# A change to a kernel

A Trainium2 kernel in raw Bass. Each change is traced through the code before it is run; then its result is given, and at the end why.

## The inputs

From the reference program:

~~~python
kernel_name = 'mk_xattn_ffn_d1_seqx_r4_7411a9'
~~~

The reference program's inputs, by name, type and shape:

~~~text
x: float32 [2, 512, 256]
ctx_1024: float32 [2, 1024, 256]
L0_xattn_cos: float32 [1024, 32]
L0_xattn_sin: float32 [1024, 32]
L0_xattn_ln_lat_g: float32 [256]
L0_xattn_ln_lat_b: float32 [256]
L0_xattn_ln_ctx_g: float32 [256]
L0_xattn_ln_ctx_b: float32 [256]
L0_xattn_Wq: float32 [256, 1024]
L0_xattn_Wkv: float32 [256, 2048]
L0_xattn_Wo: float32 [1024, 256]
L0_xattn_bo: float32 [256]
L0_ffn_wg: float32 [256, 8]
L0_ffn_W: float32 [8, 256, 256]
L0_ffn_b: float32 [8, 256]
~~~

## The kernel

This version passes the check below. Parts that the changes do not touch are left out, as marked.

~~~python
import concourse.bass as bass
from concourse import mybir
from concourse.alu_op_type import AluOpType as ALU
from contextlib import ExitStack
import math
FP32 = mybir.dt.float32
FP32R = mybir.dt.float32r
BF16 = mybir.dt.bfloat16
ACT = mybir.ActivationFunctionType
AX = mybir.AxisListType
PART = 128
BANK = 512
HEADS, DHEAD = 16, 64
EPS = 1e-5
CLIP = 11.0
SCALE = DHEAD ** -0.5
E_MIN, E_MAX = math.exp(-CLIP), math.exp(CLIP)
def xattn_moe_kernel(nc, x, ctx_1024, cos, sin, lat_g, lat_b, ctx_g, ctx_b, Wq, Wkv, Wo, bo, wg, W, b, out):
    BATCH, N, DIM = x.shape
    S = ctx_1024.shape[1]
    E = wg.shape[1]
    INNER = HEADS * DHEAD
    KT = DIM // PART
    NT = BATCH * N // PART
    NTB = N // PART
    ST = S // PART
    STA = BATCH * ST
    PAIRS = HEADS // 2
    PW = 2 * DHEAD
    PIECES = ST // 2
    CAP = BATCH * N // E
    assert BATCH == 2 and N == BANK and PW == PART and DIM == 256 and ST == 8
    x_v = x.rearrange("b (t p) d -> p (b t) d", p=PART)
    out_v = out.rearrange("b (t p) d -> p (b t) d", p=PART)
    ctx_v = ctx_1024.rearrange("b (t p) d -> p (b t) d", p=PART)
# ... lines 36 to 43 left out
    with es:
        def sb(name, shape, dt=FP32):
            return es.enter_context(nc.sbuf_tensor(name, shape, dt))
        def over(name, shape, place):
            return nc.alloc_sbuf_tensor_at(name, shape, FP32, offset=place)
        def sem(name):
            return es.enter_context(nc.semaphore(name))
        x_sb = sb("x_sb", [PART, NT, DIM])
        ctx_space = -(-nc.sbuf_base // 32) * 32
        ctxT_h = sb("ctxT_h", [PART, KT, STA * PART], FP32R)
        ctxT_l = sb("ctxT_l", [PART, KT, STA * PART], FP32R)
        x_space = -(-nc.sbuf_base // 32) * 32
        xT_h = sb("xT_h", [PART, KT, BATCH * N], FP32R)
        xT_l = sb("xT_l", [PART, KT, BATCH * N], FP32R)
# ... lines 58 to 62 left out
        P_SLOTS = 4
# ... lines 64 to 66 left out
        sinT = sb("sinT", [PART, ST, 2, 2, DHEAD // 2])
# ... lines 68 to 74 left out
        k_rot = sb("k_rot", [PART, 2, 2 * PW])
        k_nat = sb("k_nat", [PART, 2, 4, 2, DHEAD], FP32R)
# ... lines 77 to 85 left out
        lng = sb("lng", [PART, 4, KT])
        bo_b = sb("bo_b", [PART, DIM])
        wg_sb = sb("wg_sb", [PART, KT, E])
        b_sb = sb("b_sb", [E, DIM])
        GR = STA + NT
        bn = sb("bn", [PART, GR, 6])
        mv = sb("mv", [PART, GR, 2])
        var = sb("var", [PART, GR])
        std = sb("std", [PART, GR])
# ... lines 95 to 112 left out
        ctx_n = attn_T[:, 0:4, :].rearrange("p a (t d) -> p (a t) d", d=DIM)
        x_n = probs[:, :, :, :].rearrange("p a h (t d) -> p (a h t) d", d=DIM)[:, 0:NT, :]
        full = psum_acc[:, :, :].rearrange("p b (c n) -> p (b c) n", n=BANK)
        WT = over("WT", [PART, KT, E, DIM], ctx_space)
# ... lines 117 to 123 left out
        psum = es.enter_context(nc.psum_tensor("psum", [PART, 8, BANK], FP32))
        scores = [psum[:, 0:2, :], psum[:, 2:4, :]]
        PROJ = (4, 5)
        o_ps = psum[:, 6, :]
        den_ps = psum[:, 7, :]
        scratch = nc.dram_tensor("rden_scratch", [BATCH, 2 * N], FP32, kind="Internal").ap()
        x_loaded, ctx_loaded, consts_loaded = sem("x_loaded"), sem("ctx_loaded"), sem("consts_loaded")
        cs_loaded, tail_loaded, consts_made = sem("cs_loaded"), sem("tail_loaded"), sem("consts_made")
        dve_step = sem("dve_step")
        pool_step = sem("pool_step")
        var_ready, std_ready = sem("var_ready"), sem("std_ready")
        ctx_normed, x_normed = sem("ctx_normed"), sem("x_normed")
        turned, turned_high, turned_low = sem("turned"), sem("turned_high"), sem("turned_low")
        w_turned, w_copied = sem("w_turned"), sem("w_copied")
        w_loaded, w_high, w_split = sem("w_loaded"), sem("w_high"), sem("w_split")
        kv_done, kt_done, q_done = sem("kv_done"), sem("kt_done"), sem("q_done")
        v_copied, kt_copied, q_copied, q_split = sem("v_copied"), sem("kt_copied"), sem("q_copied"), sem("q_split")
        rope_terms, rope_sums, k_ready = sem("rope_terms"), sem("rope_sums"), sem("k_ready")
        s_done, exp_done, clipped, summed = sem("s_done"), sem("exp_done"), sem("clipped"), sem("summed")
        av_done, o_copied, den_done, den_copied = sem("av_done"), sem("o_copied"), sem("den_done"), sem("den_copied")
        den_turned, rden_made, rden_stored = sem("den_turned"), sem("rden_made"), sem("rden_stored")
# ... lines 145 to 151 left out
        ffn_done, ffn_added, out_stored = sem("ffn_done"), sem("ffn_added"), sem("out_stored")
        UNITS = 2 * PAIRS
        last_unit = UNITS - 1
        TURNS = 4 * BATCH * KT // 2 + BATCH * KT
        CTX_TURNS = BATCH * KT * (ST // 4)
        def above_zero(value):
            return not isinstance(value, int) or value > 0
        def turn_group(g):
            if g < CTX_TURNS:
                t4, k = divmod(g, KT)
                cols = slice(4 * t4 * PART, (4 * t4 + 4) * PART)
                return ctx_n, 4 * t4, k, ctxT_h[:, k, cols], ctxT_l[:, k, cols], 2
            t4, k = divmod(g - CTX_TURNS, KT)
            cols = slice(4 * t4 * PART, (4 * t4 + 4) * PART)
            return x_n, 4 * t4, k, xT_h[:, k, cols], xT_l[:, k, cols], 0
        def kv_bank(p):
            return 0 if p == 0 else 1
        block = es.enter_context(nc.Block())
        @block.sync
        def _(sp):
            sp.dma_start(x_sb[:, :, :], x_v).then_inc(x_loaded, 16)
            for h in range(4):
                sp.dma_start(ctx_n[:, 4 * h:4 * h + 4, :], ctx_v[:, 4 * h:4 * h + 4, :]).then_inc(ctx_loaded, 16)
            def count(value):
                return value if isinstance(value, int) else sp.snap(sp.to_reg(value))
            sp.dma_start(w_raw[:, :, 0, :], Wq_v[:, :, 0:PW]).then_inc(w_loaded, 16)
            for c in range(2):
                sp.dma_start(w_raw[:, :, 1 + c, :], Wkv_v[:, :, c, 0:PW]).then_inc(w_loaded, 16)
            for h in range(2):
                sp.dma_start(cosT[:, :, h, 0, :], cos_v).then_inc(cs_loaded, 16)
                sp.dma_start(cosT[:, :, h, 1, :], cos_v).then_inc(cs_loaded, 16)
                sp.dma_start(sinT[:, :, h, 0, :], sin_v).then_inc(cs_loaded, 16)
                sp.dma_start(sinT[:, :, h, 1, :], sin_v).then_inc(cs_loaded, 16)
            sp.dma_start(wo_sb[:, :, :], Wo_v).then_inc(tail_loaded, 16)
            sp.dma_start(wg_sb[:, :, :], wg_v).then_inc(tail_loaded, 16)
            sp.dma_start(b_sb[:, :], b).then_inc(tail_loaded, 16)
            def sum_counts(u):
                return count(u - 1), count(u + 1), count(16 * (u + 1))
            def spread_sums(counts, b_):
                before, done, stored = counts
                sp.wait_ge(den_copied, done)
                for h in range(2):
                    sp.dma_start(den_t[64 * h:64 * h + 64, b_, :], den_sb[32 * h:32 * h + 1, b_, :]).then_inc(den_turned, 16)
                sp.wait_ge(rden_made, done)
                sp.dma_start(scratch[b_, :].rearrange("(p c) -> p c", c=8), rden_t[:, b_, :]).then_inc(rden_stored, 16)
                sp.wait_ge(rden_stored, stored)
                if above_zero(before):
                    sp.wait_ge(heads_normed, before)
                for h in range(2):
                    sp.dma_start(rden_b[64 * h:64 * h + 64, b_, :],
                                 scratch[b_:b_ + 1, h * N:(h + 1) * N].broadcast_to([64, N])).then_inc(rden_spread, 16)
            def iteration(i, first=False):
                if not first:
                    sums_1 = sum_counts(2 * i - 1)
                sums_0 = sum_counts(2 * i)
                if not first:
                    spread_sums(sums_1, 1)
                spread_sums(sums_0, 0)
            iteration(0, first=True)
            with sp.Fori(1, PAIRS - 1) as i:
                iteration(i)
            spread_sums(sum_counts(last_unit - 2), 1)
            sp.wait_ge(kv_done, PIECES * UNITS)
            sp.dma_start(W_nat[:, :, :], W_v).then_inc(tail_loaded, 16)
            spread_sums(sum_counts(last_unit - 1), 0)
            spread_sums(sum_counts(last_unit), 1)
            for g in range(BATCH):
                sp.wait_ge(ffn_added, (g + 1) * NTB * E)
                sp.dma_start(out_v[:, g * NTB:(g + 1) * NTB, :], acc[:, g * NTB:(g + 1) * NTB, :]).then_inc(out_stored, 16)
            sp.wait_ge(out_stored, 16 * BATCH)
        @block.gpsimd
        def _(pool):
            steps = [0]
            def then(ins):
                steps[0] += 1
                ins.then_inc(pool_step, 1)
                pool.wait_ge(pool_step, steps[0])
            then(nc.gpsimd.memset(ident[:, :], 0.0))
            nc.gpsimd.affine_select(out=ident[:, :], in_=ident[:, :], compare_op=ALU.not_equal, fill=1.0, base=0,
                                    pattern=[[-1, PART]], channel_multiplier=1).then_inc(consts_made, 1)
            nc.gpsimd.memset(ones[:, :], 1.0).then_inc(consts_made, 1)
            with nc.allow_non_contiguous_dma(reason="256 values each"):
                for n, v in enumerate((lat_g, lat_b, ctx_g, ctx_b)):
                    pool.dma_start(lng[:, n, :], v.rearrange("(k p) -> p k", p=PART)).then_inc(consts_loaded, 16)
            pool.dma_start(bo_b[:, :], bo.rearrange("(o n) -> o n", o=1).broadcast_to([PART, DIM])).then_inc(consts_loaded, 16)
            one = ones[:, 0:1].unsqueeze(2).unsqueeze(3)
            def split_pair(i):
                pool.wait_ge(w_loaded, 48 * (i + 1))
                if above_zero(4 * i):
                    pool.wait_ge(q_done, 4 * i)
                raw_q = w_raw[:, :, 0, :].rearrange("p k (h d) -> p k h d", h=2)
                nc.gpsimd.tensor_tensor(wkv_h[:, :, :, :], w_raw[:, :, 1:3, :], one.broadcast_to([PART, KT, 2, PW]),
                                        ALU.mult).then_inc(w_high, 1)
                for c in range(2):
                    nc.gpsimd.tensor_copy(wq_h[:, :, :, c, :], raw_q).then_inc(w_high, 1)
                pool.wait_ge(w_high, 3 * (i + 1))
                nc.gpsimd.tensor_tensor(wkv_l[:, :, :, :], w_raw[:, :, 1:3, :], wkv_h[:, :, :, :].bitcast(FP32),
                                        ALU.subtract).then_inc(w_split, 1)
                for c in range(2):
                    nc.gpsimd.tensor_tensor(wq_l[:, :, :, c, :], raw_q, wq_h[:, :, :, c, :].bitcast(FP32),
                                            ALU.subtract).then_inc(w_split, 1)
            pool.wait_ge(consts_made, 2)
            split_pair(0)
            nc.gpsimd.memset(ones_b[:, :], 1.0).then_inc(consts_made, 1)
            then(nc.gpsimd.memset(upper_b[:, :], 0.0))
            nc.gpsimd.affine_select(out=upper_b[:, :], in_=upper_b[:, :], compare_op=ALU.is_ge, fill=1.0, base=0,
                                    pattern=[[-1, PART]], channel_multiplier=1).then_inc(consts_made, 1)
            for e in range(E):
                last = nc.gpsimd.memset(rank_w[:, e:e + 1], float(E - e))
            last.then_inc(consts_made, 1)
            pool.wait_ge(x_normed, 2)
            pool.wait_ge(consts_loaded, 80)
            for t in range(NT):
                last = nc.gpsimd.tensor_tensor(x_sb[:, t, :], x_sb[:, t, :], bo_b[:, :], ALU.add)
            last.then_inc(bias_added, 1)
            split_pair(1)
            with pool.Fori(2, PAIRS) as i:
                split_pair(i)
        @block.scalar
        def _(act):
            act.wait_ge(var_ready, 1)
            nc.scalar.activation(std[:, :], var[:, :], ACT.Sqrt).then_inc(std_ready, 1)
            act.wait_ge(var_ready, 2)
            nc.scalar.activation(std[:, 0:NT], var[:, 0:NT], ACT.Sqrt).then_inc(std_ready, 1)
            act.wait_ge(consts_loaded, 80)
            for g in range(TURNS):
                _, _, k, high, _, c = turn_group(g)
                act.wait_ge(turned, g + 1)
                if g >= 4:
                    act.wait_ge(turned_low, g - 3)
                for dst in (full[:, g % 4, :], high):
                    nc.scalar.activation(dst, psum[:, g % 8, :], ACT.Identity, scale=lng[:, c, k:k + 1],
                                         bias=lng[:, c + 1, k:k + 1]).then_inc(turned_high, 1)
            def copy_w(g):
                ep, k = divmod(g, KT)
                act.wait_ge(w_turned, g + 1)
                nc.scalar.copy(WT[:, k, 2 * ep:2 * ep + 2, :],
                               psum[:, PROJ[g % 2], :].rearrange("p (e f) -> p e f", e=2)).then_inc(w_copied, 1)
            def copy_v(w, bw, p):
                act.wait_ge(kv_done, PIECES * w + p + 1)
                nc.scalar.copy(v_sb[:, bw, 2 * p:2 * p + 2, :],
                               psum[:, PROJ[kv_bank(p)], 2 * PW:4 * PW].rearrange("p (t n) -> p t n", t=2)).then_inc(v_copied, 1)
            def copy_kt(w, bw, p):
                act.wait_ge(kt_done, PIECES * w + p + 1)
                nc.scalar.copy(k_stack[:, bw, :, 2 * p * PART:(2 * p + 2) * PART],
                               psum[:, PROJ[0], :].rearrange("p (h s) -> p h s", h=2)).then_inc(kt_copied, 1)
            def copy_q(w, bw, h):
                act.wait_ge(q_done, 2 * w + h + 1)
                nc.scalar.copy(q_high[:, bw, h, :], psum[:, PROJ[1], :]).then_inc(q_copied, 1)
            def copy_o(u, b_):
                act.wait_ge(av_done, ST * (u + 1))
                if above_zero(u - 1):
                    act.wait_ge(heads_normed, u - 1)
                nc.scalar.copy(o_raw[:, b_, :], o_ps).then_inc(o_copied, 1)
            def copy_den(u, b_):
                act.wait_ge(den_done, u + 1)
                if above_zero(u - 1):
                    act.wait_ge(den_turned, 32 * (u - 1))
                nc.scalar.copy(den_sb[:, b_, :], den_ps[0:64, :]).then_inc(den_copied, 1)
            def load_pair(i):
                cols = bass.ds(i * PW, PW)
                act.wait_ge(w_split, 3 * i)
                act.dma_start(w_raw[:, :, 0, :], Wq_v[:, :, cols]).then_inc(w_loaded, 16)
                for c in range(2):
                    act.dma_start(w_raw[:, :, 1 + c, :], Wkv_v[:, :, c, cols]).then_inc(w_loaded, 16)
            def unit(u, b_, before=True, after=True, load=None):
                w, bw = u + 1, 1 - b_
                for j in range(ST):
                    if j == 1 and load is not None:
                        load_pair(load)
                    c = ST * u + j
                    act.wait_ge(s_done, c + 1)
                    if above_zero(c - P_SLOTS + 1):
                        act.wait_ge(av_done, c - P_SLOTS + 1)
                        jp = (j - P_SLOTS) % ST
                        act.wait_ge(summed, (ST - 1) * (u if j >= P_SLOTS else u - 1) + max(jp, 1))
                    nc.scalar.activation(probs[:, j % P_SLOTS, :, :], scores[j % 2], ACT.Exp, scale=SCALE).then_inc(exp_done, 1)
                    if before and j == 0:
                        copy_o(u - 1, bw)
                    if before and j == 1:
                        copy_den(u - 1, bw)
                    if after:
                        if j < PIECES:
                            copy_v(w, bw, j)
                        if 2 <= j < 2 + PIECES:
                            copy_kt(w, bw, j - 2)
                        if 4 <= j < 6:
                            copy_q(w, bw, j - 4)
                    else:
                        copy_w(j)
            for p in range(PIECES):
                copy_v(0, 0, p)
                copy_kt(0, 0, p)
            for h in range(2):
                copy_q(0, 0, h)
            unit(0, 0, before=False, load=1)
            unit(1, 1)
            with act.Fori(1, PAIRS - 1) as i:
# ... lines 350 to 354 left out
            copy_den(last_unit, 1)
            for g in range(BATCH):
                ts = slice(g * NTB, (g + 1) * NTB)
                act.wait_ge(var_ready, 3 + g)
                nc.scalar.activation(std[:, ts], var[:, ts], ACT.Sqrt).then_inc(std_ready, 1)
                for k in range(KT):
                    act.wait_ge(x1_turned, KT * g + k + 1)
                    nc.scalar.copy(x_1T[:, k, g * N:(g + 1) * N], psum[:, 6 + k, :]).then_inc(x1T_copied, 1)
                act.wait_ge(shifted_made, g + 1)
                nc.scalar.activation(expd[:, ts, :], shifted[:, ts, :], ACT.Exp).then_inc(expd_made, 1)
                act.wait_ge(weight_turned, g + 1)
                nc.scalar.copy(weight_T[:, g * N:(g + 1) * N], psum[0:E, 4, :]).then_inc(weightT_copied, 1)
        @block.vector
        def _(dve):
            steps = [0]
            def then(ins):
                steps[0] += 1
                ins.then_inc(dve_step, 1)
                dve.wait_ge(dve_step, steps[0])
            def inverse_std(sl, ready):
                dve.wait_ge(std_ready, ready)
                then(nc.vector.reciprocal(rs_a[:, sl], std[:, sl]))
                then(nc.vector.tensor_tensor(rs_b[:, sl], rs_a[:, sl], rs_a[:, sl], ALU.mult))
                then(nc.vector.tensor_tensor(rs_b[:, sl], rs_b[:, sl], var[:, sl], ALU.mult))
                then(nc.vector.tensor_scalar(rs_b[:, sl], rs_b[:, sl], -0.5, 1.5, ALU.mult, ALU.add))
                then(nc.vector.tensor_tensor(rstd[:, sl], rs_a[:, sl], rs_b[:, sl], ALU.mult))
            def stats(tiles, at):
                for t in range(tiles.shape[1]):
                    last = nc.vector.bn_stats(bn[:, at + t, :], tiles[:, t, :])
                then(last)
                for t in range(tiles.shape[1]):
                    last = nc.vector.bn_aggr(mv[:, at + t, :], bn[:, at + t, :])
                then(last)
            def add_eps(sl):
                nc.vector.tensor_scalar(var[:, sl], mv[:, sl, 1], EPS, None, ALU.add).then_inc(var_ready, 1)
            def normalise(dst, src, t, at):
                return nc.vector.tensor_scalar(dst[:, t, :], src[:, t, :], mv[:, at + t, 0:1], rstd[:, at + t:at + t + 1],
                                               ALU.subtract, ALU.mult)
            dve.wait_ge(x_loaded, 16)
            stats(x_sb, 0)
            dve.wait_ge(ctx_loaded, 64)
            stats(ctx_n, NT)
            add_eps(slice(0, GR))
            inverse_std(slice(0, GR), 1)
            for t in range(NT):
                last = normalise(x_n, x_sb, t, 0)
            then(last)
            stats(x_n, 0)
            add_eps(slice(0, NT))
            for t in range(STA):
                normalise(ctx_n, ctx_n, t, NT).then_inc(ctx_normed, 1)
            inverse_std(slice(0, NT), 2)
            for t in range(NT):
                last = normalise(x_n, x_n, t, 0)
            last.then_inc(x_normed, 2)
            dve.wait_ge(cs_loaded, 128)
            then(nc.vector.tensor_scalar(sinT[:, :, :, 0, :], sinT[:, :, :, 0, :], -1.0, None, ALU.mult))
            for g in range(TURNS):
                _, _, _, high, low, _ = turn_group(g)
                dve.wait_ge(turned_high, 2 * (g + 1))
                nc.vector.tensor_tensor(low, full[:, g % 4, :], high.bitcast(FP32), ALU.subtract).then_inc(turned_low, 1)
            def rope(w, p):
                t = PIECES * w + p
                src = psum[:, PROJ[kv_bank(p)], 0:2 * PW].rearrange("p (a f c) -> p a f c", f=2, c=DHEAD // 2)
                cosv = cosT[:, 2 * p:2 * p + 2, :, :, :].rearrange("p t h f c -> p (t h) f c")
                sinv = sinT[:, 2 * p:2 * p + 2, :, :, :].rearrange("p t h f c -> p (t h) f c")
                a, bb, kr = rope_a[:, p % 2, :], rope_b[:, p % 2, :], k_rot[:, p % 2, :]
                a4 = a.rearrange("p (a f c) -> p a f c", f=2, c=DHEAD // 2)
                b4 = bb.rearrange("p (a f c) -> p a f c", f=2, c=DHEAD // 2)
                dve.wait_ge(v_copied, t + 1)
                nc.vector.tensor_tensor(a4, src, cosv, ALU.mult).then_inc(rope_terms, 1)
                nc.vector.tensor_tensor(b4, src[:, :, ::-1, :], sinv, ALU.mult).then_inc(rope_terms, 1)
                dve.wait_ge(rope_terms, 2 * (t + 1))
                if above_zero(t - 1):
                    dve.wait_ge(kt_done, t - 1)
                high = k_nat[:, p % 2, :, 0, :]
                nc.vector.tensor_tensor(high, a.rearrange("p (a d) -> p a d", a=4), bb.rearrange("p (a d) -> p a d", a=4),
                                        ALU.add).then_inc(rope_sums, 1)
                nc.vector.tensor_tensor(kr, a, bb, ALU.add).then_inc(rope_sums, 1)
                dve.wait_ge(rope_sums, 2 * (t + 1))
                nc.vector.tensor_tensor(k_nat[:, p % 2, :, 1, :], kr.rearrange("p (a d) -> p a d", a=4), high.bitcast(FP32),
                                        ALU.subtract).then_inc(k_ready, 1)
            def split_q(w, bw, h):
                dve.wait_ge(q_copied, 2 * w + h + 1)
                nc.vector.tensor_tensor(q_low[:, bw, h, :], psum[:, PROJ[1], :], q_high[:, bw, h, :].bitcast(FP32),
                                        ALU.subtract).then_inc(q_split, 1)
            def invert_sums(u, b_):
                dve.wait_ge(den_turned, 32 * (u + 1))
                if above_zero(u - 1):
                    dve.wait_ge(rden_stored, 16 * (u - 1))
                nc.vector.reciprocal(rden_t[:, b_, :], den_t[:, b_, :]).then_inc(rden_made, 1)
            def norm_heads(i, u, b_):
                dve.wait_ge(rden_spread, 32 * (u + 1))
                dve.wait_ge(o_copied, u + 1)
                dst = attn_T[:, bass.ds(i, 1), b_ * N:(b_ + 1) * N].rearrange("p o n -> p (o n)")
                nc.vector.tensor_tensor(dst, o_raw[:, b_, :], rden_b[:, b_, :], ALU.mult).then_inc(heads_normed, 1)
            def unit(i, u, b_, before=1, after=True):
                w, bw = u + 1, 1 - b_
                for j in range(ST):
                    c = ST * u + j
                    chunk = probs[:, j % P_SLOTS, :, :].rearrange("p h n -> p (h n)")
                    dve.wait_ge(exp_done, c + 1)
                    nc.vector.tensor_scalar(chunk, chunk, E_MIN, E_MAX, ALU.max, ALU.min).then_inc(clipped, 1)
                    if j >= 1:
                        dve.wait_ge(clipped, c + 1)
                        if j == 1 and before >= 2:
                            dve.wait_ge(den_done, u - 1)
                        if j >= 2:
                            dve.wait_ge(summed, (ST - 1) * u + j - 1)
                        prev = probs[:, 0, :, :].rearrange("p h n -> p (h n)") if j == 1 else psum_acc[:, b_, :]
                        nc.vector.tensor_tensor(psum_acc[:, b_, :], prev, chunk, ALU.add).then_inc(summed, 1)
                    if j == 1 and before >= 2:
                        norm_heads(i - 1, u - 2, b_)
                    if after and j < PIECES:
                        rope(w, j)
                    if j == 4 and before >= 1:
                        invert_sums(u - 1, bw)
                    if after and 4 <= j < 6:
                        split_q(w, bw, j - 4)
            for p in range(PIECES):
                rope(0, p)
            for h in range(2):
                split_q(0, 0, h)
            unit(0, 0, 0, before=0)
            unit(0, 1, 1, before=1)
            with dve.Fori(1, PAIRS - 1) as i:
# ... lines 481 to 487 left out
            for g in range(BATCH):
# ... lines 489 to 491 left out
                for n, t in enumerate(tiles):
# ... lines 493 to 495 left out
                    last.then_inc(x1_made, 1)
                dve.wait_ge(x1_made, (g + 1) * NTB)
                stats(x_1[:, ts, :], g * NTB)
                add_eps(ts)
                inverse_std(ts, 3 + g)
                for t in tiles:
                    normalise(x_1n, x_1, t, 0).then_inc(x1n_made, 1)
                dve.wait_ge(logits_done, g + 1)
                then(nc.vector.tensor_copy(logit[:, ts, :], psum[:, 4, 0:NTB * E].rearrange("p (t e) -> p t e", e=E)))
                then(nc.vector.reduce_max(lmax[:, ts], logit[:, ts, :], AX.X))
                nc.vector.tensor_tensor(shifted[:, ts, :], logit[:, ts, :], lmax[:, ts].unsqueeze(2).broadcast_to([PART, NTB, E]),
                                        ALU.subtract).then_inc(shifted_made, 1)
                dve.wait_ge(shifted_made, g + 1)
                then(nc.vector.scalar_tensor_tensor(out=first[:, ts, :], in0=shifted[:, ts, :], scalar=0.0,
# ... lines 510 to 512 left out
                then(nc.vector.tensor_tensor(mask[:, ts, :], first[:, ts, :], fmax[:, ts].unsqueeze(2).broadcast_to([PART, NTB, E]),
                                             ALU.is_equal))
                nc.vector.tensor_copy(mask_b[:, ts, :], mask[:, ts, :]).then_inc(mask_made, 1)
                dve.wait_ge(expd_made, g + 1)
                then(nc.vector.reduce_sum(esum[:, ts], expd[:, ts, :], AX.X))
# ... lines 518 to 522 left out
                nc.vector.tensor_tensor(weight[:, ts, :], weight[:, ts, :], gate[:, ts].unsqueeze(2).broadcast_to([PART, NTB, E]),
                                        ALU.mult).then_inc(weight_made, 1)
                dve.wait_ge(weight_made, g + 1)
                for n, t in enumerate(tiles):
# ... lines 527 to 529 left out
                    for e in range(E):
# ... lines 531 to 533 left out
                        nc.vector.scalar_tensor_tensor(out=acc[:, t, :], in0=psum[:, e // 2, (e % 2) * DIM:(e % 2 + 1) * DIM],
                                                       scalar=weight[:, t, e:e + 1], in1=acc[:, t, :],
                                                       op0=ALU.mult, op1=ALU.add).then_inc(ffn_added, 1)
        @block.tensor
        def _(pe):
            pe.wait_ge(consts_made, 2)
            for g in range(TURNS):
                src, t0, k, _, _, _ = turn_group(g)
                if g >= 8:
                    pe.wait_ge(turned_high, 2 * (g - 7))
                if g < CTX_TURNS:
                    pe.wait_ge(ctx_normed, t0 + 4)
                else:
                    pe.wait_ge(x_normed, 2)
                for n in range(4):
                    last = nc.tensor.transpose(psum[:, g % 8, n * PART:(n + 1) * PART],
                                               src[:, t0 + n, k * PART:(k + 1) * PART], ident[:, :])
                last.then_inc(turned, 1)
            pe.wait_ge(turned_high, 2 * TURNS)
            pe.wait_ge(turned_low, TURNS)
            def project_kv(i, w, bw, p):
                if p == 0:
                    pe.wait_ge(w_split, 3 * (i + 1))
                    if above_zero(PIECES * w):
                        pe.wait_ge(kt_copied, PIECES * w)
                elif p == 1:
                    if above_zero(2 * w):
                        pe.wait_ge(q_split, 2 * w)
                else:
                    pe.wait_ge(rope_terms, 2 * (PIECES * w + p))
                bank = psum[:, PROJ[kv_bank(p)], :].rearrange("p (c t n) -> p c t n", c=2, t=2)
                for t in range(2):
                    cols = slice((bw * ST + 2 * p + t) * PART, (bw * ST + 2 * p + t + 1) * PART)
                    terms = [(a, w_) for k in range(KT) for a, w_ in
                             ((ctxT_h[:, k, cols], wkv_h[:, k, :, :]), (ctxT_h[:, k, cols], wkv_l[:, k, :, :]),
                              (ctxT_l[:, k, cols], wkv_h[:, k, :, :]))]
                    for n, (a, w_) in enumerate(terms):
                        last = nc.tensor.matmul(bank[:, :, t, :], a, w_, start=(n == 0), stop=(n == len(terms) - 1))
                last.then_inc(kv_done, 1)
            def turn_keys(w, p):
                pe.wait_ge(k_ready, PIECES * w + p + 1)
                if p > 0:
                    pe.wait_ge(kt_copied, PIECES * w + p)
                for h in range(2):
                    for t in range(2):
                        last = nc.tensor.transpose(psum[:, PROJ[0], (2 * h + t) * PART:(2 * h + t + 1) * PART],
                                                   k_nat[:, p % 2, 2 * t + h, :, :].rearrange("p a d -> p (a d)").bitcast(FP32),
                                                   ident[:, :])
                last.then_inc(kt_done, 1)
# ... lines 583 to 607 left out
            def weigh_values(u, b_, j):
                if j == 0:
                    pe.wait_ge(v_copied, PIECES * (u + 1))
                    if above_zero(u):
                        pe.wait_ge(o_copied, u)
                pe.wait_ge(clipped, ST * u + j + 1)
                for h in range(2):
                    last = nc.tensor.matmul(o_ps[64 * h:64 * h + 64, :], v_sb[:, b_, j, h * DHEAD:(h + 1) * DHEAD],
                                            probs[:, j % P_SLOTS, h, :], start=(j == 0), stop=(j == ST - 1))
                last.then_inc(av_done, 1)
            def sum_probs(u, b_):
                pe.wait_ge(summed, (ST - 1) * (u + 1))
                if above_zero(u):
                    pe.wait_ge(den_copied, u)
                for h in range(2):
                    last = nc.tensor.matmul(den_ps[32 * h:32 * h + 32, :], ones[:, :], psum_acc[:, b_, h * N:(h + 1) * N],
                                            start=True, stop=True)
                last.then_inc(den_done, 1)
            def turn_w(g):
                ep, k = divmod(g, KT)
                if g >= 2:
                    pe.wait_ge(w_copied, g - 1)
                for n in range(4):
                    last = nc.tensor.transpose(psum[:, PROJ[g % 2], n * PART:(n + 1) * PART],
                                               W_nat[:, 4 * ep + n, k * PART:(k + 1) * PART], ident[:, :])
                last.then_inc(w_turned, 1)
            def unit(i, u, b_, before=True, after=True):
                w, bw, iw = u + 1, 1 - b_, i + b_
                for j in range(ST):
                    if j < ST - 1:
                        score(u, b_, j + 1)
                    elif after:
                        score(w, bw, 0)
                    if before and j == 1:
                        sum_probs(u - 1, bw)
                    if after:
                        if 2 <= j < 2 + PIECES:
                            turn_keys(w, j - 2)
                        if j < PIECES:
                            project_kv(iw, w, bw, j)
                        if 4 <= j < 6:
                            project_q(w, bw, j - 4)
                    else:
                        if j == 0:
                            pe.wait_ge(tail_loaded, 64)
                        turn_w(j)
                    weigh_values(u, b_, j)
            project_kv(0, 0, 0, 0)
            project_kv(0, 0, 0, 1)
            for p in range(2, PIECES):
                turn_keys(0, p - 2)
                project_kv(0, 0, 0, p)
            for h in range(2):
                turn_keys(0, h + 2)
                project_q(0, 0, h)
            score(0, 0, 0)
            unit(0, 0, 0, before=False)
            unit(0, 1, 1)
            with pe.Fori(1, PAIRS - 1) as i:
                unit(i, 2 * i, 0)
                unit(i, 2 * i + 1, 1)
            unit(PAIRS - 1, last_unit - 1, 0)
            unit(PAIRS - 1, last_unit, 1, after=False)
            sum_probs(last_unit, 1)
            for g in range(BATCH):
                ts = slice(g * NTB, (g + 1) * NTB)
                tiles = range(g * NTB, (g + 1) * NTB)
                pe.wait_ge(heads_normed, last_unit + g)
                if g == 0:
                    pe.wait_ge(w_copied, E)
                else:
                    pe.wait_ge(weightT_copied, g)
                for n, t in enumerate(tiles):
# ... lines 681 to 684 left out
                    last.then_inc(wo_done, 1)
                pe.wait_ge(x1n_made, (g + 1) * NTB)
                if g:
                    pe.wait_ge(ffn_added, g * NTB * E)
                for k in range(KT):
                    for n, t in enumerate(tiles):
# ... lines 691 to 726 left out
_INS = ['x', 'ctx_1024', 'L0_xattn_cos', 'L0_xattn_sin', 'L0_xattn_ln_lat_g', 'L0_xattn_ln_lat_b', 'L0_xattn_ln_ctx_g',
        'L0_xattn_ln_ctx_b', 'L0_xattn_Wq', 'L0_xattn_Wkv', 'L0_xattn_Wo', 'L0_xattn_bo', 'L0_ffn_wg', 'L0_ffn_W', 'L0_ffn_b']
_OUTS = [((2, 512, 256), 'float32')]
def kernel(**inputs):
# ... lines 731 to 736 left out
    for name in _INS:
        a = _np.ascontiguousarray(inputs[name])
        arrays[f"in_{name}_dram"] = a
        args.append(nc.dram_tensor(f"in_{name}_dram", a.shape, _mybir.dt.from_np(a.dtype), kind="ExternalInput").ap())
    for i, (shape, dtype) in enumerate(_OUTS):
        dt = _mybir.dt.from_np(_np.dtype(dtype))
        args.append(nc.dram_tensor(f"out_{i}_dram", shape, dt, kind="ExternalOutput").ap())
# ... lines 744 to 747 left out
~~~

## The check

Each version is built for the chip and then run in the instruction-level simulator with its race detector on. The run must end, and the outputs must be finite and agree with the reference within bounds. A version can fail by a data race, a semaphore race, a deadlock, NaN or inf, wrong values, a read of memory that it has not written, or a refusal by the build. The simulator fills memory that was never written with NaN and refuses most reads of bytes that still belong to an earlier tile. The race detector takes semaphore waits and drains, with what follows from them, as order. Queue order serves between TensorE's matmuls and transposes, except in the row-tile case below; on another engine it does not order a compute instruction's write after an earlier compute instruction's read, whatever the distance. It also counts as data races, when nothing orders them, two engines on one PSUM bank and 32-partition quadrant, reads included; two matmuls from different row tiles of one tiling mode into one bank and quadrant; and two Pool instructions in which different Q7 cores both read or both write the same 16 partitions, the cores being counted from each operand's start partition. A wait on an engine's compute instruction covers its earlier compute instructions. Most reads of SBUF or PSUM bytes last written under another tensor's name are refused, padding included.

## Change 1, to the kernel above

~~~diff
--- before.py
+++ after.py
@@ -87,7 +87,7 @@
         bo_b = sb("bo_b", [PART, DIM])
         wg_sb = sb("wg_sb", [PART, KT, E])
         b_sb = sb("b_sb", [E, DIM])
-        GR = STA + NT
+        GR = NTB + ST
         bn = sb("bn", [PART, GR, 6])
         mv = sb("mv", [PART, GR, 2])
         var = sb("var", [PART, GR])
@@ -127,18 +127,20 @@
         o_ps = psum[:, 6, :]
         den_ps = psum[:, 7, :]
         scratch = nc.dram_tensor("rden_scratch", [BATCH, 2 * N], FP32, kind="Internal").ap()
-        x_loaded, ctx_loaded, consts_loaded = sem("x_loaded"), sem("ctx_loaded"), sem("consts_loaded")
+        x_loaded = [sem(f"x_loaded_{half}") for half in range(BATCH)]
+        ctx_loaded = [sem(f"ctx_loaded_{half}") for half in range(BATCH)]
+        consts_loaded = sem("consts_loaded")
         cs_loaded, tail_loaded, consts_made = sem("cs_loaded"), sem("tail_loaded"), sem("consts_made")
         dve_step = sem("dve_step")
         pool_step = sem("pool_step")
         var_ready, std_ready = sem("var_ready"), sem("std_ready")
         ctx_normed, x_normed = sem("ctx_normed"), sem("x_normed")
-        turned, turned_high, turned_low = sem("turned"), sem("turned_high"), sem("turned_low")
+        turned, turned_full, turned_high, turned_low = sem("turned"), sem("turned_full"), sem("turned_high"), sem("turned_low")
         w_turned, w_copied = sem("w_turned"), sem("w_copied")
         w_loaded, w_high, w_split = sem("w_loaded"), sem("w_high"), sem("w_split")
         kv_done, kt_done, q_done = sem("kv_done"), sem("kt_done"), sem("q_done")
         v_copied, kt_copied, q_copied, q_split = sem("v_copied"), sem("kt_copied"), sem("q_copied"), sem("q_split")
-        rope_terms, rope_sums, k_ready = sem("rope_terms"), sem("rope_sums"), sem("k_ready")
+        rope_terms, k_summed, k_high, k_ready = sem("rope_terms"), sem("k_summed"), sem("k_high"), sem("k_ready")
         s_done, exp_done, clipped, summed = sem("s_done"), sem("exp_done"), sem("clipped"), sem("summed")
         av_done, o_copied, den_done, den_copied = sem("av_done"), sem("o_copied"), sem("den_done"), sem("den_copied")
         den_turned, rden_made, rden_stored = sem("den_turned"), sem("rden_made"), sem("rden_stored")
@@ -152,26 +154,28 @@
         ffn_done, ffn_added, out_stored = sem("ffn_done"), sem("ffn_added"), sem("out_stored")
         UNITS = 2 * PAIRS
         last_unit = UNITS - 1
-        TURNS = 4 * BATCH * KT // 2 + BATCH * KT
-        CTX_TURNS = BATCH * KT * (ST // 4)
+        TURNS = KT * (ST // 4 + 1)
+        TURN_BANKS = (0, 1, 2, 3, 6, 7)
         def above_zero(value):
             return not isinstance(value, int) or value > 0
-        def turn_group(g):
-            if g < CTX_TURNS:
-                t4, k = divmod(g, KT)
-                cols = slice(4 * t4 * PART, (4 * t4 + 4) * PART)
-                return ctx_n, 4 * t4, k, ctxT_h[:, k, cols], ctxT_l[:, k, cols], 2
-            t4, k = divmod(g - CTX_TURNS, KT)
-            cols = slice(4 * t4 * PART, (4 * t4 + 4) * PART)
-            return x_n, 4 * t4, k, xT_h[:, k, cols], xT_l[:, k, cols], 0
+        def turn_group(half, g):
+            t4, k = divmod(g, KT)
+            if t4 < ST // 4:
+                t0 = half * ST + 4 * t4
+                cols = slice(t0 * PART, (t0 + 4) * PART)
+                return ctx_n, t0, k, ctxT_h[:, k, cols], ctxT_l[:, k, cols], 2
+            t0 = half * NTB
+            cols = slice(t0 * PART, (t0 + 4) * PART)
+            return x_n, t0, k, xT_h[:, k, cols], xT_l[:, k, cols], 0
         def kv_bank(p):
             return 0 if p == 0 else 1
         block = es.enter_context(nc.Block())
         @block.sync
         def _(sp):
-            sp.dma_start(x_sb[:, :, :], x_v).then_inc(x_loaded, 16)
-            for h in range(4):
-                sp.dma_start(ctx_n[:, 4 * h:4 * h + 4, :], ctx_v[:, 4 * h:4 * h + 4, :]).then_inc(ctx_loaded, 16)
+            for half in range(BATCH):
+                sp.dma_start(x_sb[:, half * NTB:(half + 1) * NTB, :], x_v[:, half * NTB:(half + 1) * NTB, :]).then_inc(x_loaded[half], 16)
+                for h in range(2 * half, 2 * half + 2):
+                    sp.dma_start(ctx_n[:, 4 * h:4 * h + 4, :], ctx_v[:, 4 * h:4 * h + 4, :]).then_inc(ctx_loaded[half], 16)
             def count(value):
                 return value if isinstance(value, int) else sp.snap(sp.to_reg(value))
             sp.dma_start(w_raw[:, :, 0, :], Wq_v[:, :, 0:PW]).then_inc(w_loaded, 16)
@@ -251,6 +255,17 @@
                     nc.gpsimd.tensor_tensor(wq_l[:, :, :, c, :], raw_q, wq_h[:, :, :, c, :].bitcast(FP32),
                                             ALU.subtract).then_inc(w_split, 1)
             pool.wait_ge(consts_made, 2)
+            def low_keys(w, p):
+                t = PIECES * w + p
+                pool.wait_ge(k_high, t + 1)
+                nc.gpsimd.tensor_tensor(k_nat[:, p % 2, :, 1, :], k_rot[:, p % 2, :].rearrange("p (a d) -> p a d", a=4),
+                                        k_nat[:, p % 2, :, 0, :].bitcast(FP32), ALU.subtract).then_inc(k_ready, 1)
+            def iteration(i):
+                for p in range(PIECES):
+                    low_keys(2 * i + 1, p)
+                split_pair(i + 1)
+                for p in range(PIECES):
+                    low_keys(2 * i + 2, p)
             split_pair(0)
             nc.gpsimd.memset(ones_b[:, :], 1.0).then_inc(consts_made, 1)
             then(nc.gpsimd.memset(upper_b[:, :], 0.0))
@@ -259,29 +274,31 @@
             for e in range(E):
                 last = nc.gpsimd.memset(rank_w[:, e:e + 1], float(E - e))
             last.then_inc(consts_made, 1)
-            pool.wait_ge(x_normed, 2)
+            for p in range(PIECES):
+                low_keys(0, p)
+            pool.wait_ge(x_normed, 2 * BATCH)
             pool.wait_ge(consts_loaded, 80)
             for t in range(NT):
                 last = nc.gpsimd.tensor_tensor(x_sb[:, t, :], x_sb[:, t, :], bo_b[:, :], ALU.add)
             last.then_inc(bias_added, 1)
-            split_pair(1)
-            with pool.Fori(2, PAIRS) as i:
-                split_pair(i)
+            iteration(0)
+            with pool.Fori(1, PAIRS - 1) as i:
+                iteration(i)
+            for p in range(PIECES):
+                low_keys(last_unit, p)
         @block.scalar
         def _(act):
-            act.wait_ge(var_ready, 1)
-            nc.scalar.activation(std[:, :], var[:, :], ACT.Sqrt).then_inc(std_ready, 1)
-            act.wait_ge(var_ready, 2)
-            nc.scalar.activation(std[:, 0:NT], var[:, 0:NT], ACT.Sqrt).then_inc(std_ready, 1)
-            act.wait_ge(consts_loaded, 80)
-            for g in range(TURNS):
-                _, _, k, high, _, c = turn_group(g)
-                act.wait_ge(turned, g + 1)
-                if g >= 4:
-                    act.wait_ge(turned_low, g - 3)
-                for dst in (full[:, g % 4, :], high):
-                    nc.scalar.activation(dst, psum[:, g % 8, :], ACT.Identity, scale=lng[:, c, k:k + 1],
-                                         bias=lng[:, c + 1, k:k + 1]).then_inc(turned_high, 1)
+            def inverse_roots(n, sl):
+                act.wait_ge(var_ready, n)
+                nc.scalar.activation(std[:, sl], var[:, sl], ACT.Sqrt).then_inc(std_ready, 1)
+            def scale_turned(half, g):
+                _, _, k, _, _, c = turn_group(half, g)
+                n = half * TURNS + g
+                act.wait_ge(turned, n + 1)
+                if n >= 4:
+                    act.wait_ge(turned_low, n - 3)
+                nc.scalar.activation(full[:, n % 4, :], psum[:, TURN_BANKS[g], :], ACT.Identity, scale=lng[:, c, k:k + 1],
+                                     bias=lng[:, c + 1, k:k + 1]).then_inc(turned_full, 1)
             def copy_w(g):
                 ep, k = divmod(g, KT)
                 act.wait_ge(w_turned, g + 1)
@@ -291,6 +308,12 @@
                 act.wait_ge(kv_done, PIECES * w + p + 1)
                 nc.scalar.copy(v_sb[:, bw, 2 * p:2 * p + 2, :],
                                psum[:, PROJ[kv_bank(p)], 2 * PW:4 * PW].rearrange("p (t n) -> p t n", t=2)).then_inc(v_copied, 1)
+            def high_keys(w, p):
+                t = PIECES * w + p
+                act.wait_ge(k_summed, t + 1)
+                if above_zero(t - 1):
+                    act.wait_ge(kt_done, t - 1)
+                nc.scalar.copy(k_nat[:, p % 2, :, 0, :], k_rot[:, p % 2, :].rearrange("p (a d) -> p a d", a=4)).then_inc(k_high, 1)
             def copy_kt(w, bw, p):
                 act.wait_ge(kt_done, PIECES * w + p + 1)
                 nc.scalar.copy(k_stack[:, bw, :, 2 * p * PART:(2 * p + 2) * PART],
@@ -326,11 +349,13 @@
                         jp = (j - P_SLOTS) % ST
                         act.wait_ge(summed, (ST - 1) * (u if j >= P_SLOTS else u - 1) + max(jp, 1))
                     nc.scalar.activation(probs[:, j % P_SLOTS, :, :], scores[j % 2], ACT.Exp, scale=SCALE).then_inc(exp_done, 1)
-                    if before and j == 0:
+                    if before and j == 1:
                         copy_o(u - 1, bw)
-                    if before and j == 1:
+                    if before and j == 2:
                         copy_den(u - 1, bw)
                     if after:
+                        if 1 <= j < 1 + PIECES:
+                            high_keys(w, j - 1)
                         if j < PIECES:
                             copy_v(w, bw, j)
                         if 2 <= j < 2 + PIECES:
@@ -339,11 +364,27 @@
                             copy_q(w, bw, j - 4)
                     else:
                         copy_w(j)
-            for p in range(PIECES):
+            inverse_roots(1, slice(0, GR))
+            inverse_roots(2, slice(0, NTB))
+            act.wait_ge(consts_loaded, 80)
+            for g in range(TURNS):
+                scale_turned(0, g)
+            inverse_roots(3, slice(0, GR))
+            copy_v(0, 0, 0)
+            copy_v(0, 0, 1)
+            high_keys(0, 0)
+            inverse_roots(4, slice(0, NTB))
+            for p in range(2, PIECES):
+                copy_kt(0, 0, p - 2)
+                high_keys(0, p - 1)
                 copy_v(0, 0, p)
-                copy_kt(0, 0, p)
-            for h in range(2):
-                copy_q(0, 0, h)
+            high_keys(0, PIECES - 1)
+            copy_kt(0, 0, 2)
+            copy_q(0, 0, 0)
+            copy_kt(0, 0, 3)
+            copy_q(0, 0, 1)
+            for g in range(TURNS):
+                scale_turned(1, g)
             unit(0, 0, before=False, load=1)
             unit(1, 1)
             with act.Fori(1, PAIRS - 1) as i:
@@ -355,7 +396,7 @@
             copy_den(last_unit, 1)
             for g in range(BATCH):
                 ts = slice(g * NTB, (g + 1) * NTB)
-                act.wait_ge(var_ready, 3 + g)
+                act.wait_ge(var_ready, 5 + g)
                 nc.scalar.activation(std[:, ts], var[:, ts], ACT.Sqrt).then_inc(std_ready, 1)
                 for k in range(KT):
                     act.wait_ge(x1_turned, KT * g + k + 1)
@@ -390,29 +431,34 @@
             def normalise(dst, src, t, at):
                 return nc.vector.tensor_scalar(dst[:, t, :], src[:, t, :], mv[:, at + t, 0:1], rstd[:, at + t:at + t + 1],
                                                ALU.subtract, ALU.mult)
-            dve.wait_ge(x_loaded, 16)
-            stats(x_sb, 0)
-            dve.wait_ge(ctx_loaded, 64)
-            stats(ctx_n, NT)
-            add_eps(slice(0, GR))
-            inverse_std(slice(0, GR), 1)
-            for t in range(NT):
-                last = normalise(x_n, x_sb, t, 0)
-            then(last)
-            stats(x_n, 0)
-            add_eps(slice(0, NT))
-            for t in range(STA):
-                normalise(ctx_n, ctx_n, t, NT).then_inc(ctx_normed, 1)
-            inverse_std(slice(0, NT), 2)
-            for t in range(NT):
-                last = normalise(x_n, x_n, t, 0)
-            last.then_inc(x_normed, 2)
-            dve.wait_ge(cs_loaded, 128)
-            then(nc.vector.tensor_scalar(sinT[:, :, :, 0, :], sinT[:, :, :, 0, :], -1.0, None, ALU.mult))
-            for g in range(TURNS):
-                _, _, _, high, low, _ = turn_group(g)
-                dve.wait_ge(turned_high, 2 * (g + 1))
-                nc.vector.tensor_tensor(low, full[:, g % 4, :], high.bitcast(FP32), ALU.subtract).then_inc(turned_low, 1)
+            def x_stats(half):
+                dve.wait_ge(x_loaded[half], 16)
+                stats(x_sb[:, half * NTB:(half + 1) * NTB, :], 0)
+            def ctx_stats(half):
+                dve.wait_ge(ctx_loaded[half], 32)
+                stats(ctx_n[:, half * ST:(half + 1) * ST, :], NTB)
+                add_eps(slice(0, GR))
+            def normalise_rows(half):
+                x0, c0 = half * NTB, half * ST
+                inverse_std(slice(0, GR), 2 * half + 1)
+                for t in range(NTB):
+                    last = normalise(x_n, x_sb, x0 + t, -x0)
+                then(last)
+                for t in range(ST):
+                    normalise(ctx_n, ctx_n, c0 + t, NTB - c0).then_inc(ctx_normed, 1)
+                stats(x_n[:, x0:x0 + NTB, :], 0)
+                add_eps(slice(0, NTB))
+                inverse_std(slice(0, NTB), 2 * half + 2)
+                for t in range(NTB):
+                    last = normalise(x_n, x_n, x0 + t, -x0)
+                last.then_inc(x_normed, 2)
+            def split_turned(half, g):
+                _, _, _, high, low, _ = turn_group(half, g)
+                n = half * TURNS + g
+                dve.wait_ge(turned_full, n + 1)
+                nc.vector.tensor_copy(high, full[:, n % 4, :]).then_inc(turned_high, 1)
+                dve.wait_ge(turned_high, n + 1)
+                nc.vector.tensor_tensor(low, full[:, n % 4, :], high.bitcast(FP32), ALU.subtract).then_inc(turned_low, 1)
             def rope(w, p):
                 t = PIECES * w + p
                 src = psum[:, PROJ[kv_bank(p)], 0:2 * PW].rearrange("p (a f c) -> p a f c", f=2, c=DHEAD // 2)
@@ -426,14 +472,8 @@
                 nc.vector.tensor_tensor(b4, src[:, :, ::-1, :], sinv, ALU.mult).then_inc(rope_terms, 1)
                 dve.wait_ge(rope_terms, 2 * (t + 1))
                 if above_zero(t - 1):
-                    dve.wait_ge(kt_done, t - 1)
-                high = k_nat[:, p % 2, :, 0, :]
-                nc.vector.tensor_tensor(high, a.rearrange("p (a d) -> p a d", a=4), bb.rearrange("p (a d) -> p a d", a=4),
-                                        ALU.add).then_inc(rope_sums, 1)
-                nc.vector.tensor_tensor(kr, a, bb, ALU.add).then_inc(rope_sums, 1)
-                dve.wait_ge(rope_sums, 2 * (t + 1))
-                nc.vector.tensor_tensor(k_nat[:, p % 2, :, 1, :], kr.rearrange("p (a d) -> p a d", a=4), high.bitcast(FP32),
-                                        ALU.subtract).then_inc(k_ready, 1)
+                    dve.wait_ge(k_ready, t - 1)
+                nc.vector.tensor_tensor(kr, a, bb, ALU.add).then_inc(k_summed, 1)
             def split_q(w, bw, h):
                 dve.wait_ge(q_copied, 2 * w + h + 1)
                 nc.vector.tensor_tensor(q_low[:, bw, h, :], psum[:, PROJ[1], :], q_high[:, bw, h, :].bitcast(FP32),
@@ -471,10 +511,24 @@
                         invert_sums(u - 1, bw)
                     if after and 4 <= j < 6:
                         split_q(w, bw, j - 4)
-            for p in range(PIECES):
-                rope(0, p)
-            for h in range(2):
-                split_q(0, 0, h)
+            x_stats(0)
+            ctx_stats(0)
+            normalise_rows(0)
+            for g in range(TURNS):
+                split_turned(0, g)
+            dve.wait_ge(cs_loaded, 128)
+            then(nc.vector.tensor_scalar(sinT[:, :, :, 0, :], sinT[:, :, :, 0, :], -1.0, None, ALU.mult))
+            x_stats(1)
+            ctx_stats(1)
+            rope(0, 0)
+            rope(0, 1)
+            normalise_rows(1)
+            rope(0, 2)
+            rope(0, 3)
+            split_q(0, 0, 0)
+            split_q(0, 0, 1)
+            for g in range(TURNS):
+                split_turned(1, g)
             unit(0, 0, 0, before=0)
             unit(0, 1, 1, before=1)
             with dve.Fori(1, PAIRS - 1) as i:
@@ -497,7 +551,7 @@
                 dve.wait_ge(x1_made, (g + 1) * NTB)
                 stats(x_1[:, ts, :], g * NTB)
                 add_eps(ts)
-                inverse_std(ts, 3 + g)
+                inverse_std(ts, 5 + g)
                 for t in tiles:
                     normalise(x_1n, x_1, t, 0).then_inc(x1n_made, 1)
                 dve.wait_ge(logits_done, g + 1)
@@ -536,21 +590,18 @@
                                                        op0=ALU.mult, op1=ALU.add).then_inc(ffn_added, 1)
         @block.tensor
         def _(pe):
-            pe.wait_ge(consts_made, 2)
-            for g in range(TURNS):
-                src, t0, k, _, _, _ = turn_group(g)
-                if g >= 8:
-                    pe.wait_ge(turned_high, 2 * (g - 7))
-                if g < CTX_TURNS:
+            def turn_rows(half, g):
+                src, t0, k, _, _, _ = turn_group(half, g)
+                if src is ctx_n:
                     pe.wait_ge(ctx_normed, t0 + 4)
                 else:
-                    pe.wait_ge(x_normed, 2)
+                    pe.wait_ge(x_normed, 2 * (half + 1))
+                if half:
+                    pe.wait_ge(turned_full, g + 1)
                 for n in range(4):
-                    last = nc.tensor.transpose(psum[:, g % 8, n * PART:(n + 1) * PART],
+                    last = nc.tensor.transpose(psum[:, TURN_BANKS[g], n * PART:(n + 1) * PART],
                                                src[:, t0 + n, k * PART:(k + 1) * PART], ident[:, :])
                 last.then_inc(turned, 1)
-            pe.wait_ge(turned_high, 2 * TURNS)
-            pe.wait_ge(turned_low, TURNS)
             def project_kv(i, w, bw, p):
                 if p == 0:
                     pe.wait_ge(w_split, 3 * (i + 1))
@@ -651,7 +702,14 @@
                         if j == 0:
                             pe.wait_ge(tail_loaded, 64)
                         turn_w(j)
-                    weigh_values(u, b_, j)
+                    if j >= 1:
+                        weigh_values(u, b_, j - 1)
+                    elif before:
+                        weigh_values(u - 1, bw, ST - 1)
+            pe.wait_ge(consts_made, 2)
+            for g in range(TURNS):
+                turn_rows(0, g)
+            pe.wait_ge(turned_low, TURNS)
             project_kv(0, 0, 0, 0)
             project_kv(0, 0, 0, 1)
             for p in range(2, PIECES):
@@ -660,6 +718,9 @@
             for h in range(2):
                 turn_keys(0, h + 2)
                 project_q(0, 0, h)
+            for g in range(TURNS):
+                turn_rows(1, g)
+            pe.wait_ge(turned_low, 2 * TURNS)
             score(0, 0, 0)
             unit(0, 0, 0, before=False)
             unit(0, 1, 1)
@@ -668,6 +729,7 @@
                 unit(i, 2 * i + 1, 1)
             unit(PAIRS - 1, last_unit - 1, 0)
             unit(PAIRS - 1, last_unit, 1, after=False)
+            weigh_values(last_unit, 1, ST - 1)
             sum_probs(last_unit, 1)
             for g in range(BATCH):
                 ts = slice(g * NTB, (g + 1) * NTB)
~~~

### Trace

1. The hunks in order.
   - `GR`: 24 becomes 12 (NTB 4 + ST 8); touches `bn`, `mv`, `var`, `std`.
   - Semaphores: `x_loaded` and `ctx_loaded` become lists; `turned_full`, `k_summed`, `k_high` are new; `rope_sums` goes.
   - `TURNS` = 6 per half, `TURN_BANKS` = (0,1,2,3,6,7), `turn_group(half, g)`.
   - sync: loads split by half.
   - gpsimd: `low_keys` writes the low half of `k_nat`; `iteration` interleaves it with `split_pair`; the bias waits `x_normed` 4.
   - scalar: `inverse_roots`, `scale_turned` (only `full`), `high_keys`; `copy_o` moves to j==1, `copy_den` to j==2; new prologue; `var_ready` 5+g.
   - vector: statistics per half, `split_turned` makes high and low, `rope` only makes `kr`, new prologue, `inverse_std(ts, 5 + g)`.
   - tensor: `turn_rows` per half; `weigh_values` lags one chunk, the last one emitted after the loop.

2. Sizes and indices. Half 1 calls `normalise(x_n, x_sb, x0 + t, -x0)`, so `mv` index t, 0..3. For ctx, `NTB - c0` plus c0+t gives 4..11. Both fit 12. The tail uses `stats(x_1..., g * NTB)`, 0..7, which also fits. Half 1, g=4: t4=2, t0=4, `x_n` rows 4..7, columns 512..1023. Correct.

3. Counts for `var_ready`: `ctx_stats(0)` 1, `normalise_rows(0)` 2, `ctx_stats(1)` 3, `normalise_rows(1)` 4, tail 5 and 6. ACT's `inverse_roots` runs 1, 2, 3, 4 and then 5+g; `inverse_std` waits 2*half+1, 2*half+2, 5+g. These agree.

4. Does half 1 overwrite `mv` or `rstd` while half 0's last `normalise` still reads them? `x_stats(1)` writes `bn`, whose readers were covered by `then`. Its first `then(last)` waits on a later Vector instruction, which covers the earlier normalises before `bn_aggr` writes `mv`. `rstd` comes later still. `std` and `var` cross engines only through `var_ready` and `std_ready`, each waited in turn. Ordered.

5. `full[:, n % 4, :]`: ACT writes n after `turned_low` ≥ n-3, which covers group n-4's copy and subtract on Vector. Vector waits `turned_full` n+1, writes `high`, waits `turned_high` n+1, writes `low`. `tensor_copy` into an FP32R tile is the form Pool already uses for `wq_h`. Half 0's n=4 needs `turned_low` 1, which Vector gives without waiting on anything later: no cycle.

6. PSUM banks. Half 0 fills six distinct banks. Half 1 waits `turned_full` ≥ g+1 before reusing bank `TURN_BANKS[g]`, so ACT's read is done. Banks 4 and 5 (PROJ) are outside the list. `score(0, 0, 0)` follows `turned_low` 12, hence `turned_full` 12, so banks 0–3, 6 and 7 are free for scores, `o_ps` and `den_ps`.

7. Aliases. `x_n` lives in `probs` and `full` in `psum_acc`, both as views, so names match. ACT's first exp waits `s_done` 1, after all transposes of `x_n`. Vector's first write of `psum_acc` sits behind `exp_done`, which stems from `turned_low` 12, so its own earlier reads of `full` are complete. Pool's change of `x_sb` waits `x_normed` 4, after half 1's reads.

8. Key path, with t = 4w+p. Vector adds into `k_rot[p % 2]` (`k_summed`), ACT copies high (`k_high`), Pool subtracts (`k_ready`), PE transposes (`kt_done`).
   - `kr` slot: `wait_ge(k_ready, t - 1)` means Pool finished t-2, and Pool had waited on ACT's t-2 copy. Both readers are done.
   - `k_nat` high: ACT waits `kt_done` t-1, so the transpose of t-2 is done. Pool's low write inherits that through `k_high`.
   - `turn_keys` waits `k_ready` t+1, which carries `k_high` and, behind it, the rope reads of bank 4.

9. Does the removed `wait_ge(rope_sums, ...)` uncover `rope_a`? Vector now writes slot p%2 at t, while its add at t-2 reads that slot, and queue order on Vector does not cover this. The write waits `v_copied` t+1. ACT issues `copy_v` j after `high_keys(w, j - 1)`, which waited `k_summed` 4w+j, so the add at t-1 is complete. For j=0, `high_keys(w-1, 3)` came in the previous unit. In the prologue `copy_v(0,0,2)` follows `high_keys(0,0)` and `high_keys(0,1)`. The same chain orders `rope_b`. The hazard is closed by a different wait.

10. Prologue cycle test. Vector reaches `rope(0,0)` after `ctx_stats(1)` gives `var_ready` 3; ACT passes `inverse_roots(3)`, copies v 0 and 1, then waits `k_summed` 1. `rope(0,1)` needs `v_copied` 2, already issued. `normalise_rows(1)` needs `std_ready` 3, done, then gives `var_ready` 4 and waits for 4; ACT reaches that after `high_keys(0,0)`. PE's `turn_keys(0,0)` needs `k_ready` 1 from Pool, which reaches `low_keys` after `split_pair(0)` and the memsets. ACT p=2: `kt_done` 1, `k_summed` 2, `kv_done` 3 (PE: `rope_terms` 4). p=3: `kt_done` 2, `k_summed` 3, `kv_done` 4. Then `copy_kt` 2, q 0, `copy_kt` 3, q 1 match PE's order. PE's half 1 needs `ctx_normed` 12 and 16 and `x_normed` 4, all made earlier. It runs through; `project_q`'s own waits are left out.

11. Pool order: w=0; bias; `iteration(0)` covers w=1, split 1, w=2; the loop i=1..6 covers w=3..14 and splits 2..7; then w=15. `split_pair(1)` waits `q_done` 4, at unit 0 step 5, where `turn_keys(1,3)` comes first and needs `low_keys(1,3)`, issued before the split. `project_kv` for w=2 waits `w_split` 6, in unit 1. No cycle.

12. Lagged `weigh_values`. Step 0 of unit u does chunk 7 of u-1 with `bw`, the right v buffer; step 1 does chunk 0. Trip u=1: ACT j=0 exp c=8 waits `av_done` 5, chunks 0..4 done, so `copy_v` may write v tiles 0,1 of buffer 0. At j=1 `copy_o(0)` waits `av_done` 8 before v tiles 2..7 are overwritten. PE step 1 chunk 0 waits `o_copied` 1; ACT reaches `copy_o` after exp 9, whose score came in PE step 0. No cycle, and bank 6 is not shared during the copy.

13. Middle unit, later steps. ACT j=2 `copy_den` waits for `sum_probs` at PE step 1. PE step 2 `turn_keys(w,0)` needs `high_keys(w,0)` at ACT j=1. ACT j=3 `high_keys(w,2)` waits `kt_done` 4w+1 from PE step 2, and PE step 3 needs `high_keys(w,1)` from ACT j=2, issued before `copy_v` 2. ACT j=4 exp waits `av_done` 8u+1, PE step 1. Each need is earlier in its queue. The last unit has no `after`; `weigh_values(last_unit, 1, ST - 1)` brings `av_done` to 128 before `sum_probs`.

14. Probs slots: exp c waits `av_done` c-3, so chunk c-4 is read out in spite of the lag; PE emits that weigh at step c-3, before it can need exp c. Loads: each half has its own semaphore, and `ctx_loaded[half]` is waited to the full 32. The Trainium skill states that only the full count shows all data landed, and here it is the full count.

15. Weighing. No printed line gives a fault. The riskiest access is the `rope_a`/`rope_b` rewrite after `rope_sums` went; it is closed by `act.wait_ge(k_summed, t + 1)` ahead of `copy_v` and Vector's `wait_ge(v_copied, t + 1)`. The left-out score and `project_q` lines remain a small risk. The forecast is a pass.

Verdict before the run: it passes the check (chance of passing: 86 in 100).

### Result

The version passed the check.

## Why change 1 passed

A near version failed with a semaphore race:

~~~text
SemaphoreRace: DVE (I-974) waits for semaphore $100 x_loaded >= 16, which can be met by SP (I-59) (incremented it to 16) and also by SP (I-62) (incremented it to 32): on hardware the wait may pass after either.
~~~

From that version to this one:

~~~diff
--- before.py
+++ after.py
@@ -128,5 +128,7 @@
         den_ps = psum[:, 7, :]
         scratch = nc.dram_tensor("rden_scratch", [BATCH, 2 * N], FP32, kind="Internal").ap()
-        x_loaded, ctx_loaded, consts_loaded = sem("x_loaded"), sem("ctx_loaded"), sem("consts_loaded")
+        x_loaded = [sem(f"x_loaded_{half}") for half in range(BATCH)]
+        ctx_loaded = [sem(f"ctx_loaded_{half}") for half in range(BATCH)]
+        consts_loaded = sem("consts_loaded")
         cs_loaded, tail_loaded, consts_made = sem("cs_loaded"), sem("tail_loaded"), sem("consts_made")
         dve_step = sem("dve_step")
@@ -172,7 +174,7 @@
         def _(sp):
             for half in range(BATCH):
-                sp.dma_start(x_sb[:, half * NTB:(half + 1) * NTB, :], x_v[:, half * NTB:(half + 1) * NTB, :]).then_inc(x_loaded, 16)
+                sp.dma_start(x_sb[:, half * NTB:(half + 1) * NTB, :], x_v[:, half * NTB:(half + 1) * NTB, :]).then_inc(x_loaded[half], 16)
                 for h in range(2 * half, 2 * half + 2):
-                    sp.dma_start(ctx_n[:, 4 * h:4 * h + 4, :], ctx_v[:, 4 * h:4 * h + 4, :]).then_inc(ctx_loaded, 16)
+                    sp.dma_start(ctx_n[:, 4 * h:4 * h + 4, :], ctx_v[:, 4 * h:4 * h + 4, :]).then_inc(ctx_loaded[half], 16)
             def count(value):
                 return value if isinstance(value, int) else sp.snap(sp.to_reg(value))
@@ -431,8 +433,8 @@
                                                ALU.subtract, ALU.mult)
             def x_stats(half):
-                dve.wait_ge(x_loaded, 16 * (half + 1))
+                dve.wait_ge(x_loaded[half], 16)
                 stats(x_sb[:, half * NTB:(half + 1) * NTB, :], 0)
             def ctx_stats(half):
-                dve.wait_ge(ctx_loaded, 32 * (half + 1))
+                dve.wait_ge(ctx_loaded[half], 32)
                 stats(ctx_n[:, half * ST:(half + 1) * ST, :], NTB)
                 add_eps(slice(0, GR))
~~~

The near version broke at the split of the loads. Earlier each count was the whole total of its semaphore: one DMA and `dve.wait_ge(x_loaded, 16)`, four DMAs and `dve.wait_ge(ctx_loaded, 64)`. With halves, SP issues both `x_sb` loads without a wait between them, so a shared semaphore reaches 32 and a wait for 16 is a partial count.

The near version did that. Its message has DVE (I-974) waiting for `x_loaded >= 16`, met by SP (I-59) or SP (I-62). The passing version names `x_loaded[half]`: one DMA adds 16 and `dve.wait_ge(x_loaded[half], 16)` asks for all of it. `ctx_loaded[half]` receives two DMAs and is waited to 32, again its whole total. The message names only `x_loaded`; the shared `ctx_loaded` wait for 32 of 64 likely had the same fault, not run on its own.

The deciding rule is in the message and in the Trainium skill's DMA page: a DMA's 16 comes from engines that finish independently, so two DMAs in flight on one semaphore can fill a count before the first has landed. `stats` could then read stale rows on a chip (not run).

The key chain also holds: `high_keys` waits `k_summed` before the next `copy_v`, which protects `rope_a` and `rope_b` after `rope_sums` went.

The trace in hindsight. The forecast was right. Step 14 decided the load question: "each half has its own semaphore" and the full 32 for `ctx_loaded[half]`. It gave this one short passage, left the `x_loaded[half]` count of 16 unstated, and step 15 ranked the `rope_a` rewrite as riskiest, while the near version broke at the loads. Steps 10 and 15 rested on left-out lines of `project_q` and, in step 15, `score`. The pass settles these doubts for the simulator only.

To carry over. When one load is split into parts that are waited for separately, check that every wait asks for the whole total its semaphore can have reached by then, unless each increment it leaves out is ordered after those it counts; a partial count over DMAs in flight together needs one semaphore per part.
